# A change to a kernel

A Trainium2 kernel in raw Bass. Each change is traced through the code before it is run; then its result is given, and at the end why.

## The inputs

From the reference program:

~~~python
kernel_name = 'mk_adaln_attn_ffn_d1_seqx_r4_448bc6'
~~~

The reference program's inputs, by name, type and shape:

~~~text
x: float32 [32, 64, 1024]
itok_B_3_7: int32 [32]
itok_B_6_15: int32 [32]
L0_cond_weight: float32 [8, 1024, 1024]
L0_attn_w_qkv: float32 [3072, 1024]
L0_attn_q_ln_w: float32 [1024]
L0_attn_q_ln_b: float32 [1024]
L0_attn_k_ln_w: float32 [1024]
L0_attn_k_ln_b: float32 [1024]
L0_attn_w_out: float32 [1024, 1024]
L0_cond2_base_weight: float32 [1024, 1024]
L0_cond2_base_bias: float32 [1024]
L0_cond2_lora_A_w: float32 [32, 16, 1024]
L0_cond2_lora_B_w: float32 [32, 1024, 16]
L0_ffn_W: float32 [1024, 1024]
L0_ffn_b: float32 [1024]
L0_ffn_A: float32 [64, 1024]
L0_ffn_B: float32 [1024, 64]
L0_ffn_gate_w: float32 [4, 1024]
L0_ffn_gate_b: float32 [4]
~~~

## The kernel

This version passes the check below. Parts that the changes do not touch are left out, as marked.

~~~python
from contextlib import ExitStack
from functools import partial
import numpy as np
import concourse.bass as bass
from concourse import mybir
ALU = mybir.AluOpType
ACT = mybir.ActivationFunctionType
AX_X = mybir.AxisListType.X
F32 = mybir.dt.float32
F32R = mybir.dt.float32r
I32 = mybir.dt.int32
P = 128
# ... lines 13 to 15 left out
QUARTERS = 4
RAW_SLOTS = 6
Q, K, V, O, G, F = range(6)
def adaln_attention_ffn(nc, x, ids_expert, ids_lora, w_cond, w_qkv, q_w, q_b, k_w, k_b, w_out,
                        w_base, b_base, lora_a, lora_b, w_ffn, b_ffn, ffn_a, ffn_b, gate_w, gate_b, out):
    B, S, D = x.shape
    E = w_cond.shape[0]
    KC = D // P
    NT = B * S // P
    PAIRS = NT // 2
    HEADS = 32
    DH = D // HEADS
    QO = D // QUARTERS
    OB = QO // P
    HC = KC // 2
    SQ = 32
    NB = P // SQ
    PASSES = 2 * QUARTERS
    STEPS = PASSES * NT
    PACK = 8
    RANK = lora_a.shape[1]
    N_LORA = lora_a.shape[0]
    MAXR = ffn_a.shape[0]
    NG = gate_w.shape[0]
    AG = MAXR + NG
    R2 = 2 * RANK
    FCH = (D + AG) // 3
# ... lines 43 to 49 left out
    assert OB == 2 and E * OB == NT and KC == 2 * HC
# ... lines 51 to 55 left out
    wc_rows = w_cond.rearrange("e (q ob p) (h i) -> q h e ob p i", q=QUARTERS, p=P, h=2)
    wq_rows = w_qkv[0:D, :].rearrange("(o p) (h i) -> o h p i", p=P, h=2)
    x_halves = x.rearrange("b s d -> (b s) d").rearrange("(t p) (h i) -> t h p i", p=P, h=2)
    w_rows = {Q: w_qkv[0:D, :], K: w_qkv[D:2 * D, :], V: w_qkv[2 * D:3 * D, :], O: w_out, G: w_ffn}
    base_cols = w_base.rearrange("(k p) (i n) -> i p k n", p=P, n=P)
    lora_b_rows = lora_b.rearrange("n (o p) r -> n p o r", p=P)
    ffn_b_rows = ffn_b.rearrange("(o p) r -> p o r", p=P)
# ... lines 63 to 69 stand in the diff
    b_d = nc.dram_tensor("b_d", (FW,), F32).ap()
    act_src = {Q: cT_d, K: cT_d, V: cT_d, O: tr_d[V], F: tr_d[O]}
    with ExitStack() as ctx:
        def sb(name, shape, dt=F32, scope=ctx):
            return scope.enter_context(nc.sbuf_tensor(name, shape, dt))
        def sem(name):
            return ctx.enter_context(nc.semaphore(name))
        def sem2(name):
            return [sem(f"{name}{u}") for u in range(2)]
        ident = sb("ident", [P, P])
        ids_sb = sb("ids_sb", [1, 2 * B], I32)
        ids_pack = sb("ids_pack", [1, B // PACK], I32)
        ln_cols = sb("ln_cols", [P, 4, KC * NB])
# ... lines 83 to 88 left out
        cond = ExitStack()
        wc = [sb(f"wc{h}", [P, E, HC, 2, QO], F32R, cond) for h in range(2)]
        x_st = sb("x_st", [P, 3, HC, 2, 2, S], F32R, cond)
        over_w = sb("over_w", [P, 2 * KC * (D + FX) + HEADS * S - 4 * E * HC * QO - 3 * HC * 2 * P], F32, cond)
        x_in = sb("x_in", [P, 3, HC, P], F32, cond)
        over_act = sb("over_act", [P, 5 * D - 3 * HC * P], F32, cond)
        x_tr = sb("x_tr", [P, 3, HC, P], F32, cond)
# ... lines 96 to 102 stand in the diff
        w0_hi = sb("w0_hi", [P, KC, D], F32R, early)
        w0_lo = sb("w0_lo", [P, KC, D], F32R, early)
        alibi = sb("alibi", [P, HEADS, S], F32, early)
# ... lines 106 to 118 left out
        w_hi = {Q: w0_hi, K: w1_hi, V: w0_hi, O: w1_hi, G: wg_hi, F: w1_hi}
        w_lo = {Q: w0_lo, K: w1_lo, V: w0_lo, O: w1_lo, G: wg_lo, F: w1_lo}
        act_raw = sb("act_raw", [P, 2, KC, P])
# ... lines 122 to 156 left out
        wps = [bank("wps0"), bank("wps1")]
        xps = [bank(f"xps{n}") for n in range(4)]
        acc3 = [acc[0], acc[1], wps[0]]
        ids_packed = sem("ids_packed")
        ids_in, ident_ready, cols_in, cols_scaled, consts_ready = (
            sem(n) for n in ("ids_in", "ident_ready", "cols_in", "cols_scaled", "consts_ready"))
        x_loaded, xT_stored, xT_loaded = ([sem(f"{n}{r}") for r in range(3)] for n in ("x_loaded", "xT_stored", "xT_loaded"))
        x_turned = sem("x_turned")
# ... lines 165 to 173 stand in the diff
        acc_done = [sem2(f"acc_done{c}_") for c in range(3)]
        acc_free = [sem(f"acc_free{c}") for c in range(3)]
        stats_step, var_ready, std_ready, ln_scaled = (sem(n) for n in ("stats_step", "var_ready", "std_ready", "ln_scaled"))
        nat_ready, turned, tr_ready, tr_stored = (sem2(n) for n in ("nat_ready", "turned", "tr_ready", "tr_stored"))
        q_loaded, k_loaded, scores_done, scores_biased, max_ready, shifted, exp_ready, sum_ready, rsum_ready, probs_ready, pT_done = (
            sem(n) for n in ("q_loaded", "k_loaded", "scores_done", "scores_biased", "max_ready", "shifted",
                             "exp_ready", "sum_ready", "rsum_ready", "probs_ready", "pT_done"))
        pT_ready, pT_used = sem2("pT_ready"), sem2("pT_used")
        alibi_step, v_spread = sem("alibi_step"), sem("v_spread")
        res_loaded, out_stored = (sem2(n) for n in ("res_loaded", "out_stored"))
        mask_ready, bb_in, wb_loaded, bias_cleared, bias_add_in, bias_step, bias_col_ready, bias_stored, bias_row_in = (
            sem(n) for n in ("mask_ready", "bb_in", "wb_loaded", "bias_cleared", "bias_add_in", "bias_step",
                             "bias_col_ready", "bias_stored", "bias_row_in"))
        la_loaded, gl_loaded, fb_loaded = sem2("la_loaded"), sem2("gl_loaded"), sem2("fb_loaded")
        ident_r_ready, comb_hi, g_stored = (sem(n) for n in ("ident_r_ready", "comb_hi", "g_stored"))
        la_ready = sem("la_ready")
        u_done, u_masked, u_step, u_split, uT_done, u_ready = (
            sem(n) for n in ("u_done", "u_masked", "u_step", "u_split", "uT_done", "u_ready"))
        la_hi_ready, la_lo_ready = sem("la_hi_ready"), sem("la_lo_ready")
# ... lines 193 to 201 stand in the diff
                eng.sem_inc(counter, 1)
        def over_steps(main, tail):
            for i in range(STEPS):
                main(i)
                if i >= 2 and place(i - 2)[1]:
                    tail(i - 2)
        def place(i):
            n, t = divmod(i, NT)
            return n // 2, n % 2, t, t % 2
        def c_tiles(i):
            q, _, t, _ = place(i)
            return PAIRS * q + t // 2
        def wc_blocks(i):
            n, t = divmod(i, NT)
            if t >= NT - 2:
                return ()
# ... lines 218 to 224 stand in the diff
                o, h = divmod(b, 2)
                return tuple(w[:, HC * h:HC * (h + 1), o * P:(o + 1) * P] for w in (w0_hi, w0_lo))
            e, ob = divmod(b, OB)
            return tuple(wc[n % 2][:, e, :, a, ob * P:(ob + 1) * P] for a in range(2))
        def over_phases(eng, before, main, prep, tail, mid):
            for p in (Q, K, V, O):
# ... lines 231 to 240 left out
                if p != O:
# ... lines 242 to 260 left out
        def over_last(eng, main, tail):
# ... lines 262 to 267 left out
            with eng.Fori(0, PAIRS - 2) as j:
                pair(j)
            pair(PAIRS - 2)
            main(NT - 1, PAIRS - 1, 1)
            tail(NT - 2, PAIRS - 1, 0)
            tail(NT - 1, PAIRS - 1, 1)
        def uses(p, i):
            return PAIRS * min(p, G) + (GT // 2 if p == F else 0) + i
        def tiles_before(p):
            return NT * min(p, G) + (GT if p == F else 0)
# ... lines 278 to 284 stand in the diff
            return slice(0, R2 + FCH) if c == 0 else slice(R2 + c * FCH, R2 + (c + 1) * FCH)
        def last_part(c, first=0, end=FCH):
            off = R2 if c == 0 else 0
            return acc3[c][:, off + first:off + end]
        def nothing(*_):
# ... lines 290 to 294 left out
        def _(sp):
# ... lines 296 to 298 left out
            def load_columns(n):
                with nc.allow_non_contiguous_dma(reason="layer norm weights by square"):
                    for a in range(NB):
                        sp.dma_start(ln_cols[a * SQ:(a + 1) * SQ, n, :],
                                     (q_w, q_b, k_w, k_b)[n].rearrange("(m j) -> j m", j=SQ)).then_inc(cols_in, 16)
            def load_squares(dst, rows, loaded):
                for b, part in enumerate(rows):
                    sp.dma_start(dst[b * SQ:(b + 1) * SQ, :].rearrange("i (k a j) -> i k a j", k=KC, a=NB), part).then_inc(loaded, 16)
            def load_block(g):
# ... lines 308 to 312 left out
                rows = wq_rows[b // 2, b % 2, :, :] if n == PASSES else wc_rows[n // 2, n % 2, b // OB, b % OB, :, :]
                sp.dma_start(wc_raw[:, g % RAW_SLOTS, :, :].rearrange("p k n -> p (k n)"), rows).then_inc(wc_loaded[g % RAW_SLOTS], 16)
            def load_x(i):
                if i >= 3:
                    sp.wait_ge(x_turned, i - 2)
                _, h, t, _ = place(i)
                sp.dma_start(x_in[:, i % 3, :, :].rearrange("p k n -> p (k n)"), x_halves[t, h, :, :]).then_inc(x_loaded[i % 3], 16)
            def store_xT(i):
                _, h, t, u = place(i)
                sp.wait_ge(x_copied[u], i // 2 + 1)
                sp.dma_start(xT_d[t, :, HC * h:HC * (h + 1), :], x_tr[:, i % 3, :, :]).then_inc(xT_stored[i % 3], 16)
            def load_xT(i):
# ... lines 325 to 337 stand in the diff
                if i + 4 < 2 * NT:
                    load_x(i + 4)
                if i + 2 < 2 * NT:
                    store_xT(i + 2)
                if 2 * NT <= i + 5 < STEPS:
                    load_xT(i + 5)
                for g in wc_blocks(i):
                    load_block(g + RAW_SLOTS)
                if 0 <= i - 3 * NT < 4:
                    load_columns(i - 3 * NT)
                if i == STEPS - NT:
                    load_w(K, 0)
                if i == STEPS - 8:
                    for w in range(2):
                        load_act(Q, w, 0, w)
            def load_w(p, b):
                if not (p == K and isinstance(b, int) and b == 0):
# ... lines 355 to 358 left out
                elif p == O:
                    for g in range(4):
                        src = w_out.rearrange("n (c g d) -> n g c d", g=4, d=DH)[bass.ds(b * P, P), g, :, :]
                        sp.dma_start(w_raw[:, g * KC * DH:(g + 1) * KC * DH].rearrange("p (c d) -> p c d", d=DH), src).then_inc(w_loaded, 16)
                else:
                    squares = w_rows[p][bass.ds(b * P, P), :].rearrange("(a i) (k b j) -> b i k a j", i=SQ, k=KC, j=SQ)
                    load_squares(w_raw[:, :], [squares[n, :, :, :, :] for n in range(NB)], w_loaded)
            def load_act(p, t, i, u):
                sp.wait_ge(act_lo_ready[u], uses(p, i))
                if p == Q and isinstance(t, int) and t < 2:
                    sp.wait_ge(x_turned, 2 * NT)
                    sp.wait_ge(cT_stored[u], 16 * (PAIRS * (QUARTERS - 1) + 1) + 1)
                if p == O:
                    sp.wait_ge(tr_stored[u], 16 * (uses(V, i) + 1) + 1)
                if p == F:
                    sp.wait_ge(tr_stored[u], 16 * (uses(O, i) + 1) + 1)
                if p == G:
                    if t in COLUMN_TILES:
                        sp.dma_start(act_raw[:, u, :, :], base_cols[COLUMN_TILES[t], :, :, :]).then_inc(act_loaded[u], 16)
                        return
                    for n in range(P // RANK):
                        adapter = sp.value_load(ids_sb[0:1, bass.ds(B + P // RANK * ADAPTER_TILES[t] + n, 1)], min_val=0, max_val=N_LORA - 1)
# ... lines 381 to 388 stand in the diff
            def turned_tile(src, t):
                squares = src[bass.ds(t, 1), :, :].rearrange("o (a j) (k b i) -> b j (o k) a i", j=SQ, k=KC, i=SQ)
                return [squares[n, :, :, :, :] for n in range(NB)]
            def load_lora_a(t):
                adapters = [sp.value_load(ids_sb[0:1, bass.ds(B + 2 * t + s, 1)], min_val=0, max_val=N_LORA - 1) for s in range(2)]
                if isinstance(t, int) and t == 0:
                    for w in range(2):
                        sp.wait_ge(tr_stored[w], 16 * uses(O, PAIRS) + 1)
                else:
                    sp.wait_ge(la_ready, t)
                for s, n in enumerate(adapters):
                    squares = lora_a[bass.ds(n, 1), :, :].rearrange("a r (k b j) -> b (a r) k j", b=NB, j=SQ)
                    for b in range(NB):
                        sp.dma_start(la_sq[b * SQ + s * RANK:b * SQ + (s + 1) * RANK, :, :], squares[b, :, :, :]).then_inc(la_loaded[s], 16)
# ... lines 403 to 426 left out
            def spread_bias():
                sp.wait_ge(bias_stored, 32)
                for w in range(2):
                    sp.wait_ge(tr_stored[w], 16 * uses(O, PAIRS) + 1)
# ... lines 431 to 497 left out
            def tail(p, t, i, u):
                sp.wait_ge(tr_ready[u], uses(p, i) + 2)
                dst = (tr_d[p][bass.ds(t, 1), :, :, :].rearrange("a p k n -> p (a k n)") if p == V
                       else tr_d[p][bass.ds(t, 1), :, :].rearrange("a p d -> p (a d)"))
                sp.dma_start(dst, tr_sb[:, 1 if p == V else u, :, :].rearrange("p k n -> p (k n)")).then_inc(tr_stored[u], 16)
            def tail_last(t, i, u):
                sp.wait_ge(acc_free[2], GT + t + 2)
# ... lines 505 to 518 left out
            for u in range(2):
                sp.wait_ge(cT_stored[u], 16 * QUARTERS * PAIRS + 1)
            over_phases(sp, nothing, main, prep, tail, nothing)
            over_combine(sp, main_combine, tail)
            over_last(sp, main_last, tail_last)
            for u in range(2):
                sp.wait_ge(out_stored[u], 16 * PAIRS + 1)
                sp.wait_ge(tr_stored[u], 16 * PAIRS * 4 + 1)
# ... lines 527 to 529 left out
        def _(pe):
            start(pe, from_one_pe)
            pe.wait_ge(ident_ready, 2)
            def turn_x(i):
# ... lines 534 to 559 stand in the diff
                if s == 0 and i >= 2:
                    pe.wait_ge(c_summed, 2 * i - 2)
                for k in range(HC):
                    for a in range(2):
                        last = nc.tensor.matmul(acc[u][:, s * QO:(s + 1) * QO], x_st[:, i % 3, k, s, :, :].rearrange("p a n -> p (a n)"),
                                                wc[h][:, bass.ds(e, 1), k, a, :].rearrange("p e n -> p (e n)"),
                                                start=(k == 0 and a == 0), stop=(k == HC - 1 and a == 1))
                if s:
                    last.then_inc(cpair_done, 1)
            def step(i):
                nonlocal packed
                if i + 2 < 2 * NT:
                    turn_x(i + 2)
                if 2 * i % PACK == 0:
                    pe.reg_mov(word, packs[2 * i % B // PACK])
                    packed = pe.snap(word, min_val=0, max_val=E ** PACK - 1)
# ... lines 576 to 582 stand in the diff
                    if s < len(late):
                        turn_block(late[s])
            packed = None
            word = pe.alloc_register("word")
            for g in range(NT):
                turn_block(g)
                if g in (NT // 2, NT // 2 + 2):
                    turn_x((g - NT // 2) // 2)
# ... lines 591 to 597 stand in the diff
                rows = AG if isinstance(b, int) and b == KC else P
                extra = 16 if rows == AG else 0
                pe.wait_ge(w_loaded, 16 * loads(p, b) + extra)
                raw = w_raw[0:rows, :]
                for h in range(2):
                    pe.wait_ge(w_lo_ready[h], blocks(p, b))
                    for k in range(4):
                        last = nc.tensor.transpose(wps[h][:, k * P:k * P + rows],
                                                   raw[:, (4 * h + k) * P:(4 * h + k + 1) * P], ident[0:rows, 0:rows])
                    last.then_inc(w_turned[h], 1)
            def turn_u(t, step):
                if step == 6:
                    pe.wait_ge(u_split, t + 1)
                    nc.tensor.transpose(wps[1][:, P:2 * P], u_parts[:, :, :].rearrange("p a r -> p (a r)"), ident[:, :]).then_inc(uT_done, 1)
            def turn_gated(t, step):
                if step == 10:
                    pe.wait_ge(a_ready, 2 * t + 2)
                    nc.tensor.transpose(wps[1][:, 0:P], a_parts[:, :, :].rearrange("p a r -> p (a r)"), ident[:, :]).then_inc(aT_done, 1)
# ... lines 616 to 620 left out
            def turn_ffn_b():
                for w in range(2):
                    pe.wait_ge(fb_loaded[w], 16)
                    pe.wait_ge(tr_ready[w], uses(O, PAIRS) + 1)
                for r in range(2):
                    for o in range(4):
                        last = nc.tensor.transpose(xps[2 + r][:, o * P:(o + 1) * P], ffn_b_nat[:, 4 * r + o, :], ident[:, :])
                last.then_inc(fb_turned, 1)
            def scores_all(t, i, u):
                pe.wait_ge(q_loaded, 16 * NB * (t + 1))
                pe.wait_ge(k_loaded, 16 * NB * (t + 1))
                if isinstance(t, int) and t == 0:
                    for w in range(2):
                        pe.wait_ge(tr_ready[w], uses(V, 0) + 1)
                else:
                    pe.wait_ge(scores_biased, 4 * t + 1)
                    for w in range(2):
                        pe.wait_ge(pT_ready[w], 2 * t + 1)
                for half in range(2):
                    if half and not (isinstance(t, int) and t == 0):
                        pe.wait_ge(tr_ready[1 - u], uses(V, i + u) + 1)
                    for c in range(KC):
                        for g in (2 * half, 2 * half + 1):
                            rows = slice(DH * g, DH * g + DH)
                            for s in range(2):
                                last = nc.tensor.matmul(xps[g][s * S:(s + 1) * S, c * S:(c + 1) * S],
                                                        q_in[rows, c, s * S:(s + 1) * S], k_in[rows, c, s * S:(s + 1) * S],
                                                        start=True, stop=True)
                            if c == KC - 1:
                                last.then_inc(scores_done, 1)
            def turn_probs(t, g):
                pe.wait_ge(probs_ready, 4 * t + g + 1)
                pe.wait_ge(pT_ready[g % 2], 2 * t + g // 2 + 1)
                for n in range(4):
                    h = 8 * g + 2 * n
                    last = nc.tensor.transpose(xps[g % 2][:, n * P:(n + 1) * P],
                                               scores[:, h:h + 2, :].rearrange("p h k -> p (h k)"), ident[:, :])
                last.then_inc(pT_done, 1)
# ... lines 659 to 662 left out
            def products(p, u, c, dst, cols, close, between=nothing):
                done = 0
                for k in range(KC):
                    for n, (a, w) in enumerate(((act_hi, w_hi[p]), (act_hi, w_lo[p]), (act_lo, w_hi[p]))):
                        last = nc.tensor.matmul(dst, a[:, u, k, :], w[:, k, cols], start=(k == 0 and n == 0),
# ... lines 668 to 671 left out
                return last
            def main(p, t, i, u):
# ... lines 674 to 676 left out
                if p == V and not (isinstance(t, int) and t == 0):
                    late = (t - 1, i + u - 1, 1 - u)
                if p == O and isinstance(t, int) and t == 0:
                    late = (NT - 1, PAIRS - 1, 1)
                if late:
# ... lines 682 to 690 stand in the diff
                pe.wait_ge(act_hi_ready[u], uses(G, i) + 1)
                pe.wait_ge(act_lo_ready[u], uses(G, i) + 1)
                if t == 0:
                    pe.wait_ge(ident_r_ready, 1)
                n = COLUMN_TILES.get(t, 0)
                for c in range(3):
                    pe.wait_ge(acc_free[c], (NT * G if c < 2 else 0) + t + 1)
                    first, end = (max(c * FCH, min((c + 1) * FCH, AG + m * P)) for m in (n, n + 1))
                    plain = t not in COLUMN_TILES or first == end
                    last = products(G, u, c, acc3[c][:, 0:FCH], slice(c * FCH, (c + 1) * FCH), True)
                    if not plain:
                        last = nc.tensor.matmul(acc3[c][:, first - c * FCH:end - c * FCH], ident_r[:, :],
                                                ident_r[:, first - AG - n * P:end - AG - n * P],
                                                start=False, stop=True, skip_group_check=True)
                    last.then_inc(acc_done[c][u], 1)
                    if t == GT - 1 and c == 1:
                        turn_ffn_b()
            def main_last(t, i, u):
                pe.wait_ge(act_hi_ready[u], uses(F, i) + 1)
                pe.wait_ge(act_lo_ready[u], uses(F, i) + 1)
# ... lines 711 to 714 left out
                for c in range(3):
                    pe.wait_ge(acc_free[c], (tiles_before(F) if c < 2 else GT) + t + 1)
                    cols = last_cols(c)
                    between = partial((nothing, turn_u, turn_gated)[c], t)
                    last = products(F, u, c, acc3[c][:, 0:cols.stop - cols.start], cols, True, between)
                    if c == 0:
                        last.then_inc(u_done, 1)
# ... lines 722 to 730 left out
                for c in range(3):
                    first = AG if c == 0 else 0
                    for n, w in enumerate((fb_hi, fb_lo)):
                        last = nc.tensor.matmul(last_part(c, first), aT_st[:, :], w[:, 0, c * FCH + first - AG:(c + 1) * FCH - AG],
                                                start=False, stop=(n == 1), skip_group_check=True)
                    last.then_inc(acc_done[c][u], 1)
# ... lines 737 to 739 left out
            def tail(p, t, i, u):
                if p == V:
                    pe.wait_ge(v_spread, t + 1)
                    pe.wait_ge(tr_ready[1 - u], uses(V, i + u) + 1)
                    def weigh_v(g):
                        pe.wait_ge(pT_ready[g % 2], 2 * t + g // 2 + 2)
                        for s in range(2):
                            for n in range(4):
                                hp = 4 * g + n
                                col = hp // 2 % 4 * P + s * S
                                last = nc.tensor.matmul(xps[2 + hp // 8][S * (hp % 2):S * (hp % 2) + S, col:col + S],
                                                        v_bd[:, s, hp, :], pT_sb[:, g % 2, n, s * S:(s + 1) * S], start=True, stop=True)
                        last.then_inc(pT_used[g % 2] if g < 3 else turned[u], 1)
# ... lines 753 to 756 left out
            over_phases(pe, before, main, prep, tail, nothing)
            before(G)
            over_combine(pe, main_combine, tail)
            over_last(pe, main_last, nothing)
        @block.scalar
# ... lines 762 to 772 stand in the diff
                if n >= 2 and b == 0:
                    act.wait_ge(cpair_done, NT * (n - 1))
                nc.scalar.activation(wc_place(g)[0], wc_bank(g)[:, :].rearrange("p (k n) -> p k n", k=HC), ACT.Copy).then_inc(wc_hi_ready, 1)
            def x_hi(i):
                u = i % 2
                if i < 2 * NT:
                    act.wait_ge(x_turned, i + 1)
                    src = xps[2 + u][:, :].rearrange("p (k s n) -> p k s n", s=2, n=S)
                else:
                    act.wait_ge(xT_loaded[i % 3], 16 * len(range(2 * NT + (i - 2 * NT) % 3, i + 1, 3)))
                    src = x_tr[:, i % 3, :, :].rearrange("p k (s n) -> p k s n", s=2)
                if i >= 3:
                    act.wait_ge(cpair_done, i - 2)
                nc.scalar.activation(x_st[:, i % 3, :, :, 0, :], src, ACT.Copy).then_inc(xs_hi_ready, 1)
                if i < 2 * NT and u == 0:
                    if i >= 3:
                        act.wait_ge(xT_stored[i % 3], 16 * (i // 3))
                    nc.scalar.activation(x_tr[:, i % 3, :, :].rearrange("p k n -> p (k n)"), xps[2][:, :], ACT.Copy).then_inc(x_copied[0], 1)
            def low_half(i):
                u = i % 2
                act.wait_ge(cpair_done, i + 1)
                if i >= 1:
                    act.wait_ge(c_summed, 2 * i)
                nc.scalar.activation(c_low[:, :], acc[u][S:P, :], ACT.Copy).then_inc(c_low_ready, 1)
            def step(i):
                if i + 2 < STEPS:
                    x_hi(i + 2)
                late = wc_blocks(i)
                for g in late[:1]:
                    block_hi(g)
                low_half(i)
                for g in late[1:]:
                    block_hi(g)
                if i == STEPS - 3:
                    split_act(Q, 0, 0, 0)
            def split_w(p, b):
# ... lines 809 to 813 left out
                for h in range(2):
                    act.wait_ge(w_turned[h], blocks(p, b) + 1)
                    cols = slice(0, AG) if last_block else bass.ds(off + b * P, P)
                    nc.scalar.activation(w_hi[p][:, 4 * h:4 * h + 4, cols],
                                         wps[h][:, :].rearrange("p (k n) -> p k n", k=4)[:, :, 0:n], ACT.Copy).then_inc(w_hi_ready[h], 1)
# ... lines 819 to 884 left out
            def before_last():
                act.wait_ge(fb_turned, 1)
                for r in range(2):
                    nc.scalar.activation(fb_hi[:, 0, r * 512:(r + 1) * 512], xps[2 + r][:, :], ACT.Copy).then_inc(fb_hi_ready, 1)
            def main_last(t, i, u):
# ... lines 890 to 897 left out
                act.wait_ge(acc_free[2], GT + t + 1)
                nc.scalar.activation(aT_st[:, :], wps[1][:, 0:P], ACT.Copy).then_inc(aT_ready, 1)
            def prep(p, b):
                split_w(p + 1, b)
            def tail(p, t, i, u):
# ... lines 903 to 906 left out
                act.wait_ge(turned[u], uses(p, i) + 2)
                act.wait_ge(tr_stored[1 - u], 16 * uses(p, i + u) + 1)
                for h in range(2):
                    last = nc.scalar.activation(tr_sb[:, 1, 4 * h:4 * h + 4, :].rearrange("p k n -> p (k n)"), xps[2 + h][:, :], ACT.Copy)
                last.then_inc(tr_ready[u], 1)
            def mid(p, t, i, u):
# ... lines 913 to 916 left out
                else:
                    act.wait_ge(turned[1 - u], uses(V, i + u) + 1)
                for c in range(2):
                    act.wait_ge(acc_free[c], NT * V + t + 2)
                heads = v_nat[:, :].rearrange("p (a two g d) -> p g a two d", two=2, g=4, d=DH)
                for s in range(2):
                    pairs = v_bd[:, s, :, :].rearrange("p (g m) d -> p g m d", g=4)
                    for two in range(2):
                        last = nc.scalar.activation(pairs[two * S:(two + 1) * S, :, :, two * DH:(two + 1) * DH],
                                                    heads[s * S:(s + 1) * S, :, :, two, :], ACT.Copy)
                last.then_inc(v_spread, 1)
            nc.scalar.activation(std_rstd[:, 0:1], eps_col[:, 0:1], ACT.Copy)
            for g in range(NT):
# ... lines 930 to 938 stand in the diff
            over_last(act, main_last, nothing)
        @block.vector
        def _(dve):
            start(dve, from_one_dve)
# ... lines 943 to 948 left out
            def block_lo(g):
                dve.wait_ge(wc_hi_ready, g + 1)
                hi, lo = wc_place(g)
# ... lines 952 to 957 stand in the diff
                        dve.wait_ge(x_copied[0], i // 2 + 1)
# ... lines 959 to 965 stand in the diff
                    nc.vector.tensor_copy(x_tr[:, i % 3, :, :].rearrange("p k n -> p (k n)"), xps[3][:, :]).then_inc(x_copied[1], 1)
            def add_halves(i, s):
                q, h, t, u = place(i)
                dve.wait_ge(c_low_ready, i + 1)
                if h:
                    dve.wait_ge(c_turned[u], c_tiles(i) + 1)
                    dst = c_sum[s * S:(s + 1) * S, u, :]
                else:
                    if q:
# ... lines 975 to 980 stand in the diff
            def step(i):
                if i + 2 < STEPS:
                    x_lo(i + 2)
                late = wc_blocks(i)
                for g in late[:1]:
                    block_lo(g)
                for s in range(2):
                    add_halves(i, s)
                for g in late[1:]:
                    block_lo(g)
                if i == STEPS - 2:
                    first_act_lo()
            for g in range(NT):
# ... lines 994 to 1004 stand in the diff
                for h in range(2):
                    dve.wait_ge(w_hi_ready[h], blocks(p, b) + 1)
                    cols = slice(0, AG) if last_block else bass.ds(off + b * P, P)
                    nc.vector.tensor_tensor(w_lo[p][:, 4 * h:4 * h + 4, cols],
                                            wps[h][:, :].rearrange("p (k n) -> p k n", k=4)[:, :, 0:n],
                                            w_hi[p][:, 4 * h:4 * h + 4, cols].bitcast(F32), ALU.subtract).then_inc(w_lo_ready[h], 1)
            def clip_v(t, i, u, c):
                if not (isinstance(t, int) and t == 0):
                    dve.wait_ge(v_spread, t)
                else:
                    dve.wait_ge(tr_stored[0], 16 * uses(V, 0) + 1)
                dve.wait_ge(acc_done[c][u], uses(V, i) + 1)
                nc.vector.tensor_scalar(v_nat[:, c * 512:(c + 1) * 512], acc[c][:, :], CLIP, -CLIP, ALU.min, ALU.max).then_inc(acc_free[c], 1)
            def bias_max(t, g):
                n, part = 4 * t + g, scores[:, 8 * g:8 * g + 8, :]
                dve.wait_ge(scores_done, n + 1)
                nc.vector.tensor_tensor(part, xps[g][:, :].rearrange("p (h k) -> p h k", k=S), alibi[:, 8 * g:8 * g + 8, :], ALU.add).then_inc(scores_biased, 1)
                dve.wait_ge(scores_biased, n + 2)
# ... lines 1023 to 1031 left out
            def softmax(t, clip):
                if isinstance(t, int) and t == 0:
                    dve.wait_ge(alibi_step, HEADS + 5)
                    for w in range(2):
                        dve.wait_ge(tr_ready[w], uses(V, 0) + 1)
                        dve.wait_ge(turned[w], uses(V, 0) + 1)
# ... lines 1038 to 1047 left out
            def turn_out(p, i, u):
                dve.wait_ge(tr_stored[u], 16 * uses(p, i) + 1)
                nc.vector.transpose(tr_sb[:, u, :, :].rearrange("p k n -> p (k n)"), nat[:, u, :]).then_inc(turned[u], 1)
                if p == O:
                    dve.wait_ge(turned[u], uses(p, i) + 2)
                    dve.sem_inc(tr_ready[u], 1)
            def turn_w(p, b):
                dve.wait_ge(w_loaded, 16 * loads(p, b))
                for h in range(2):
                    dve.wait_ge(w_lo_ready[h], blocks(p, b))
                    nc.vector.transpose(wps[h][:, :], w_raw[:, h * 512:(h + 1) * 512]).then_inc(w_turned[h], 1)
            def main(p, t, i, u):
                if p in (Q, K) and u == 1 and not (isinstance(t, int) and t == NT - 1):
                    turn_w(p + 1, i + 1)
                if p in (Q, K):
                    n = NT * p + t
                    dve.wait_ge(turned[u], uses(p, i) + 1)
# ... lines 1065 to 1073 stand in the diff
                        dve.wait_ge(acc_free[c], n + 2)
                        nc.vector.bn_stats(bn_st[:, c, :], nat[:, u, c * 512:(c + 1) * 512]).then_inc(stats_step, 1)
                    dve.wait_ge(stats_step, 3 * n + 2)
# ... lines 1077 to 1082 left out
                    nc.vector.tensor_scalar(nat[:, u, :], nat[:, u, :], mean_var[:, 0:1], std_rstd[:, 1:2],
                                            ALU.subtract, ALU.mult).then_inc(nat_ready[u], 1)
# ... lines 1085 to 1087 left out
                    for n, op in enumerate((ALU.mult, ALU.add)):
                        dve.wait_ge(turned[u] if n == 0 else ln_scaled, (uses(p, i) + 2) if n == 0 else NT * p + t + 1)
                        col = ln_cols[:, 2 * p + n, :].unsqueeze(2).to_broadcast([P, KC * NB, SQ])
                        nc.vector.tensor_tensor(squares, squares, col, op).then_inc(tr_ready[u] if n else ln_scaled, 1)
# ... lines 1092 to 1099 left out
                if p == O and isinstance(t, int) and t == NT - 1:
                    for w in range(2):
                        dve.wait_ge(turned[w], uses(V, PAIRS) + 1)
                    nc.vector.tensor_copy(ident_r[:, :], ident[:, :]).then_inc(ident_r_ready, 1)
                if p == O:
                    dve.wait_ge(turned[u], uses(p, i) + 1)
                    if isinstance(t, int) and t == 0:
                        dve.wait_ge(turned[1], uses(O, 0) + 1)
                    dve.wait_ge(res_loaded[u], 16 * i + 16)
                    for c in range(2):
                        dve.wait_ge(acc_done[c][u], uses(p, i) + 1)
                        part = (slice(None), u, slice(c * 512, (c + 1) * 512))
                        nc.vector.tensor_tensor(nat[part], acc[c][:, :], aux[part], ALU.add).then_inc(acc_free[c], 1)
                    if isinstance(t, int) and t == 0:
                        dve.wait_ge(v_spread, NT)
                    for c in range(2):
                        dve.wait_ge(acc_free[c], NT * O + t + 2)
# ... lines 1117 to 1175 left out
            def main_last(t, i, u):
# ... lines 1177 to 1183 left out
                for c in range(3):
                    dve.wait_ge(acc_done[c][u], (uses(F, 0) if c < 2 else GT // 2) + i + 1)
                    first = AG if c == 0 else 0
                    nc.vector.tensor_tensor(nat[:, u, c * FCH + first - AG:(c + 1) * FCH - AG], last_part(c, first),
                                            bias_row[:, c * FCH + first:(c + 1) * FCH], ALU.add).then_inc(acc_free[c], 1)
            def gates(t):
# ... lines 1190 to 1195 left out
                nc.vector.tensor_scalar(gate[:, 1, :], ag[:, MAXR:AG], gate[:, 0, 0:1], None, ALU.subtract).then_inc(gate_step, 1)
# ... lines 1197 to 1211 left out
                nc.vector.tensor_tensor(a_parts[:, 1, :].bitcast(F32R), a_msk[:, :], a_parts[:, 0, :], ALU.subtract).then_inc(a_ready, 1)
# ... lines 1213 to 1216 left out
            over_phases(dve, nothing, main, prep, nothing, nothing)
            over_combine(dve, main_combine, nothing)
            dve.wait_ge(mask_ready, 3)
            before_last()
            over_last(dve, main_last, nothing)
        @block.gpsimd
        def _(pool):
            nc.gpsimd.memset(ident[:, :], 0.0).then_inc(ident_ready, 1)
            nc.gpsimd.memset(eps_col[:, :], LN_EPS).then_inc(consts_ready, 1)
            pool.wait_ge(ident_ready, 1)
            nc.gpsimd.affine_select(out=ident[:, :], in_=ident[:, :], compare_op=ALU.not_equal, fill=1.0, base=0,
                                    pattern=[[-1, P]], channel_multiplier=1).then_inc(ident_ready, 1)
            def add_parts(i):
                q, h, t, u = place(i)
                if not h:
# ... lines 1232 to 1238 stand in the diff
            def build_alibi(part):
                if part == 0:
                    nc.gpsimd.memset(v_bd[:, :, :, :], 0.0).then_inc(alibi_step, 1)
# ... lines 1242 to 1257 left out
            def shift(t):
                for g in range(4):
                    part = scores[:, 8 * g:8 * g + 8, :]
                    pool.wait_ge(max_ready, 4 * t + g + 1)
                    nc.gpsimd.tensor_tensor(part, part, smax[:, 8 * g:8 * g + 8].unsqueeze(2).to_broadcast([P, 8, S]), ALU.subtract).then_inc(shifted, 1)
            def main(p, t, i, u):
# ... lines 1264 to 1273 left out
                if p == K and isinstance(t, int) and t in (0, NT - 3):
                    pool.wait_ge(act_lo_ready[1 - u], uses(K, i + u) + 1)
                    build_alibi({0: 3, NT - 3: 4}[t])
            def main_combine(t, i, u):
                if t + 1 < GT:
                    split_act(G, i + u, 1 - u)
                else:
                    split_act(F, 0, 0)
                if t == 0:
                    for w in range(2):
                        pool.wait_ge(tr_ready[w], uses(V, 0) + 1)
                    nc.gpsimd.memset(u_mask, 0.0).then_inc(mask_ready, 1)
                    pool.wait_ge(mask_ready, 1)
                    for n in range(2):
                        nc.gpsimd.memset(u_mask[n * S:(n + 1) * S, n * RANK:(n + 1) * RANK], 1.0).then_inc(mask_ready, 1)
                    pool.wait_ge(mask_ready, 3)
# ... lines 1290 to 1296 stand in the diff
_INS = ["x", "itok_B_3_7", "itok_B_6_15", "L0_cond_weight", "L0_attn_w_qkv", "L0_attn_q_ln_w", "L0_attn_q_ln_b",
        "L0_attn_k_ln_w", "L0_attn_k_ln_b", "L0_attn_w_out", "L0_cond2_base_weight", "L0_cond2_base_bias",
        "L0_cond2_lora_A_w", "L0_cond2_lora_B_w", "L0_ffn_W", "L0_ffn_b", "L0_ffn_A", "L0_ffn_B",
# ... lines 1300 to 1315 left out
~~~

## The check

Each version is built for the chip and then run in the instruction-level simulator with its race detector on. The run must end, and the outputs must be finite and agree with the reference within bounds. A version can fail by a data race, a semaphore race, a deadlock, NaN or inf, wrong values, a read of memory that it has not written, or a refusal by the build. The simulator fills memory that was never written with NaN and refuses most reads of bytes that still belong to an earlier tile. The race detector takes semaphore waits and drains, with what follows from them, as order. Queue order serves between TensorE's matmuls and transposes, except in the row-tile case below; on another engine it does not order a compute instruction's write after an earlier compute instruction's read, whatever the distance. It also counts as data races, when nothing orders them, two engines on one PSUM bank and 32-partition quadrant, reads included; two matmuls from different row tiles of one tiling mode into one bank and quadrant; and two Pool instructions in which different Q7 cores both read or both write the same 16 partitions, the cores being counted from each operand's start partition. A wait on an engine's compute instruction covers its earlier compute instructions. Most reads of SBUF or PSUM bytes last written under another tensor's name are refused, padding included.

## Change 1, to the kernel above

~~~diff
--- before.py
+++ after.py
@@ -63,7 +63,7 @@
     def dram(name, chunked):
         return nc.dram_tensor(name, (NT, P, KC, P) if chunked else (NT, P, D), F32).ap()
     xT_d = dram("xT_d", True)
-    cT_d = dram("cT_d", True)
+    cT_d = dram("cT_d", False)
     tr_d = {Q: dram("qT_d", False), K: dram("kT_d", False), V: dram("attT_d", True),
             O: dram("x1T_d", False)}
     g_d = nc.dram_tensor("g_d", (NT, R2, 2, FW), F32).ap()
@@ -96,7 +96,7 @@
         c_part = sb("c_part", [P, NT, QO], F32, cond)
         wc_raw = sb("wc_raw", [P, RAW_SLOTS, HC, P], F32, cond)
         c_sum = sb("c_sum", [P, 2, QO], F32, cond)
-        cT_sb = sb("cT_sb", [P, 2, OB, P], F32, cond)
+        cT_sb = sb("cT_sb", [P, 2, QO], F32, cond)
         c_low = sb("c_low", [S, 2 * QO], F32, cond)
         cond.close()
         early = ExitStack()
@@ -165,9 +165,9 @@
         x_copied = sem2("x_copied")
         wc_loaded = [sem(f"wc_loaded{r}") for r in range(RAW_SLOTS)]
         wc_turned, wc_hi_ready, wc_lo_ready = (sem(n) for n in ("wc_turned", "wc_hi_ready", "wc_lo_ready"))
-        xs_hi_ready, xs_lo_ready, cpair_done, c_low_ready, c_summed = (
-            sem(n) for n in ("xs_hi_ready", "xs_lo_ready", "cpair_done", "c_low_ready", "c_summed"))
-        c_ready, c_turned, cT_ready, cT_stored = (sem2(n) for n in ("c_ready", "c_turned", "cT_ready", "cT_stored"))
+        xs_hi_ready, cpair_done, c_low_ready, c_summed = (
+            sem(n) for n in ("xs_hi_ready", "cpair_done", "c_low_ready", "c_summed"))
+        xs_lo_ready, c_ready, c_turned, cT_stored = (sem2(n) for n in ("xs_lo_ready", "c_ready", "c_turned", "cT_stored"))
         w_loaded = sem("w_loaded")
         w_turned, w_hi_ready, w_lo_ready = (sem2(n) for n in ("w_turned", "w_hi_ready", "w_lo_ready"))
         act_loaded, act_hi_ready, act_lo_ready = (sem2(n) for n in ("act_loaded", "act_hi_ready", "act_lo_ready"))
@@ -193,9 +193,9 @@
         fb_turned, fb_hi_ready, fb_lo_ready = (sem(n) for n in ("fb_turned", "fb_hi_ready", "fb_lo_ready"))
         ag_done, ag_ready, gate_step, gate_exp, a_ready, aT_done, aT_ready = (
             sem(n) for n in ("ag_done", "ag_ready", "gate_step", "gate_exp", "a_ready", "aT_done", "aT_ready"))
-        from_one_pe = [*turned, *c_turned, *pT_used]
-        from_one_act = [*cT_ready, *tr_ready, *pT_ready]
-        from_one_dve = [*acc_free, scores_biased]
+        from_one_pe = [*turned, *pT_used]
+        from_one_act = [*tr_ready, *pT_ready]
+        from_one_dve = [*acc_free, *c_turned, scores_biased]
         from_one_sp = [*cT_stored, *tr_stored, *out_stored]
         def start(eng, counters):
             for counter in counters:
@@ -218,7 +218,7 @@
             first = NT * (n + 1) + (2 * t if t < 2 else t + 2)
             return (first, first + 1) if t < 2 else (first,)
         def wc_bank(g):
-            return (xps[0], xps[1], wps[1])[g % 3]
+            return (xps[0], xps[1], wps[1], wps[0])[g % 4]
         def wc_place(g):
             n, b = divmod(g, NT)
             if n == PASSES:
@@ -278,7 +278,8 @@
         def acts_in(p, i, u):
             last = GT if p == F else 2 * i + u if p == G else -1
             adapters = sum(t % 2 == u and t <= last for t in ADAPTER_TILES)
-            return 16 * (uses(p, i) + 1 + (P // RANK - 1) * adapters + ((NB - 1) * (i + 1) if p == F else 0))
+            return 16 * (uses(p, i) + 1 + (P // RANK - 1) * adapters + (NB - 1) * (PAIRS * 3 if p >= O else uses(p, i) + 1)
+                     + ((NB - 1) * (i + 1) if p == F else 0))
         def blocks(p, b):
             return KC * (p - 1) + b
         def last_cols(c):
@@ -325,13 +326,13 @@
                 if i < 2 * NT + 3:
                     for r in range(3):
                         sp.wait_ge(xT_stored[r], 16 * ((i - 1 - r) // 3 if i - 3 < 2 * NT else 0))
-                sp.wait_ge(xs_lo_ready, i - 2)
+                sp.wait_ge(xs_lo_ready[1 - i % 2], (i - 3) // 2 + 1)
                 _, h, t, _ = place(i)
                 sp.dma_start(x_tr[:, i % 3, :, :], xT_d[t, :, HC * h:HC * (h + 1), :]).then_inc(xT_loaded[i % 3], 16)
             def store_c(i):
                 q, _, t, u = place(i)
-                sp.wait_ge(cT_ready[u], c_tiles(i) + 2)
-                sp.dma_start(cT_d[t, :, OB * q:OB * q + OB, :], cT_sb[:, u, :, :]).then_inc(cT_stored[u], 16)
+                sp.wait_ge(c_turned[u], c_tiles(i) + 2)
+                sp.dma_start(cT_d[t, :, QO * q:QO * (q + 1)], cT_sb[:, u, :]).then_inc(cT_stored[u], 16)
             def step(i):
                 if i >= 3 and place(i - 3)[1]:
                     store_c(i - 3)
@@ -381,8 +382,8 @@
                         sp.dma_start(act_raw[:, u, :, n * RANK:(n + 1) * RANK],
                                      lora_b_rows[bass.ds(adapter, 1), :, :, :].rearrange("a p o r -> p (a o) r")).then_inc(act_loaded[u], 16)
                     return
-                if p == F:
-                    load_squares(act_raw[:, u, :, :].rearrange("p k n -> p (k n)"), turned_tile(tr_d[O], t), act_loaded[u])
+                if p in (Q, K, V, F):
+                    load_squares(act_raw[:, u, :, :].rearrange("p k n -> p (k n)"), turned_tile(act_src[p], t), act_loaded[u])
                     return
                 sp.dma_start(act_raw[:, u, :, :].rearrange("p k n -> p (k n)"),
                              act_src[p][bass.ds(t, 1), :, :, :].rearrange("a p k n -> p (a k n)")).then_inc(act_loaded[u], 16)
@@ -534,26 +535,18 @@
                 u = i % 2
                 pe.wait_ge(x_loaded[i % 3], 16 * (i // 3 + 1))
                 if i >= 2:
-                    pe.wait_ge(xs_lo_ready, i - 1)
+                    pe.wait_ge(xs_lo_ready[u], i // 2)
                     pe.wait_ge(x_copied[u], i // 2)
                 for k in range(HC):
                     last = nc.tensor.transpose(xps[2 + u][:, k * P:(k + 1) * P], x_in[:, i % 3, k, :], ident[:, :])
                 last.then_inc(x_turned, 1)
             def turn_block(g):
                 pe.wait_ge(wc_loaded[g % RAW_SLOTS], 16 * (g // RAW_SLOTS + 1))
-                if g >= 3:
-                    pe.wait_ge(wc_lo_ready, g - 2)
+                if g >= 4:
+                    pe.wait_ge(wc_lo_ready, g - 3)
                 for k in range(HC):
                     last = nc.tensor.transpose(wc_bank(g)[:, k * P:(k + 1) * P], wc_raw[:, g % RAW_SLOTS, k, :], ident[:, :])
                 last.then_inc(wc_turned, 1)
-            def turn_c(i):
-                u = i % 2
-                pe.wait_ge(c_ready[u], c_tiles(i) + 1)
-                pe.wait_ge(cT_ready[u], c_tiles(i) + 1)
-                pe.wait_ge(cT_ready[1 - u], c_tiles(i) + u + 1)
-                for ob in range(OB):
-                    last = nc.tensor.transpose(wps[0][:, u * QO + ob * P:u * QO + (ob + 1) * P], c_sum[:, u, ob * P:(ob + 1) * P], ident[:, :])
-                last.then_inc(c_turned[u], 1)
             def expert_products(i, s, packed):
                 _, h, t, u = place(i)
                 e = packed // E ** ((2 * t + s) % PACK) % E
@@ -576,7 +569,7 @@
                 if i % NT == 0:
                     pe.wait_ge(wc_lo_ready, i + NT)
                 pe.wait_ge(xs_hi_ready, i + 1)
-                pe.wait_ge(xs_lo_ready, i + 1)
+                pe.wait_ge(xs_lo_ready[i % 2], i // 2 + 1)
                 late = wc_blocks(i)
                 for s in range(2):
                     expert_products(i, s, packed)
@@ -591,7 +584,7 @@
                 if g == NT // 2:
                     pe.wait_ge(ids_packed, PACK)
                     packs = [pe.value_load(ids_pack[0:1, n:n + 1], min_val=0, max_val=E ** PACK - 1) for n in range(B // PACK)]
-            over_steps(step, turn_c)
+            over_steps(step, nothing)
             pe.wait_ge(wc_lo_ready, NT * (PASSES + 1))
             pe.wait_ge(c_summed, 2 * STEPS)
             def turn_w(p, b):
@@ -682,9 +675,6 @@
                     scores_all(*late)
                 for c in range(2):
                     pe.wait_ge(acc_free[c], NT * p + t + 1)
-                    if p == Q and isinstance(t, int) and t == 0 and c == 1:
-                        turn_c(STEPS - 2)
-                        turn_c(STEPS - 1)
                     between = partial(turn_early, late[0]) if late and c else nothing
                     products(p, u, c, acc[c][:, :], slice(c * 512, (c + 1) * 512), True, between).then_inc(acc_done[c][u], 1)
             def main_combine(t, i, u):
@@ -762,11 +752,6 @@
         def _(act):
             start(act, from_one_act)
             act.wait_ge(consts_ready, 1)
-            def copy_c(i):
-                u = i % 2
-                act.wait_ge(c_turned[u], c_tiles(i) + 2)
-                act.wait_ge(cT_stored[u], 16 * c_tiles(i) + 1)
-                nc.scalar.activation(cT_sb[:, u, :, :].rearrange("p o n -> p (o n)"), wps[0][:, u * QO:(u + 1) * QO], ACT.Copy).then_inc(cT_ready[u], 1)
             def block_hi(g):
                 n, b = divmod(g, NT)
                 act.wait_ge(wc_turned, g + 1)
@@ -930,9 +915,7 @@
                 block_hi(g)
                 if g in (NT // 2, NT // 2 + 2):
                     x_hi((g - NT // 2) // 2)
-            over_steps(step, copy_c)
-            for i in range(STEPS - 2, STEPS):
-                copy_c(i)
+            over_steps(step, nothing)
             over_phases(act, nothing, main, prep, tail, mid)
             over_combine(act, main_combine, tail)
             before_last()
@@ -952,6 +935,8 @@
                 nc.vector.tensor_tensor(lo, wc_bank(g)[:, :].rearrange("p (k n) -> p k n", k=HC), hi.bitcast(F32), ALU.subtract).then_inc(wc_lo_ready, 1)
             def x_lo(i):
                 u = i % 2
+                if i >= 2 * NT and u:
+                    return
                 dve.wait_ge(xs_hi_ready, i + 1)
                 if i < 2 * NT:
                     if u == 0:
@@ -959,7 +944,7 @@
                     src = xps[2 + u][:, :].rearrange("p (k s n) -> p k s n", s=2, n=S)
                 else:
                     src = x_tr[:, i % 3, :, :].rearrange("p k (s n) -> p k s n", s=2)
-                nc.vector.tensor_tensor(x_st[:, i % 3, :, :, 1, :], src, x_st[:, i % 3, :, :, 0, :].bitcast(F32), ALU.subtract).then_inc(xs_lo_ready, 1)
+                nc.vector.tensor_tensor(x_st[:, i % 3, :, :, 1, :], src, x_st[:, i % 3, :, :, 0, :].bitcast(F32), ALU.subtract).then_inc(xs_lo_ready[u], 1)
                 if i < 2 * NT and u == 1:
                     if i >= 3:
                         dve.wait_ge(xT_stored[i % 3], 16 * (i // 3))
@@ -975,6 +960,11 @@
                         dve.wait_ge(c_ready[u], c_tiles(i) - PAIRS + 1)
                     dst = c_part[s * S:(s + 1) * S, t, :]
                 nc.vector.tensor_tensor(dst, acc[u][0:S, s * QO:(s + 1) * QO], c_low[:, s * QO:(s + 1) * QO], ALU.add).then_inc(c_summed, 1)
+            def turn_c(i):
+                u = i % 2
+                dve.wait_ge(c_ready[u], c_tiles(i) + 1)
+                dve.wait_ge(cT_stored[u], 16 * c_tiles(i) + 1)
+                nc.vector.transpose(cT_sb[:, u, :], c_sum[:, u, :]).then_inc(c_turned[u], 1)
             def first_act_lo():
                 dve.wait_ge(act_hi_ready[0], 1)
                 nc.vector.tensor_tensor(act_lo[:, 0, :, :], act_raw[:, 0, :, :], act_hi[:, 0, :, :].bitcast(F32), ALU.subtract).then_inc(act_lo_ready[0], 1)
@@ -994,11 +984,11 @@
                 block_lo(g)
                 if g in (NT // 2, NT // 2 + 2):
                     x_lo((g - NT // 2) // 2)
-            over_steps(step, nothing)
+            over_steps(step, turn_c)
             dve.wait_ge(cols_in, 64 * NB)
             nc.vector.tensor_scalar(ln_cols[:, 0:2, :], ln_cols[:, 0:2, :], SCALE, None, ALU.mult).then_inc(cols_scaled, 1)
             for w in range(2):
-                dve.wait_ge(c_ready[w], QUARTERS * PAIRS)
+                turn_c(STEPS - 2 + w)
             def split_w(p, b):
                 last_block = isinstance(b, int) and b == KC
                 n, off = (AG, 0) if last_block else (P, AG if p == G else 0)
@@ -1065,9 +1055,6 @@
                     for c in range(2):
                         dve.wait_ge(acc_done[c][u], uses(p, i) + 1)
                         nc.vector.tensor_scalar(nat[:, u, c * 512:(c + 1) * 512], acc[c][:, :], CLIP, -CLIP, ALU.min, ALU.max).then_inc(acc_free[c], 1)
-                    if p == Q and isinstance(t, int) and t == 0:
-                        for w in range(2):
-                            dve.wait_ge(cT_ready[w], QUARTERS * PAIRS + 1)
                     if isinstance(t, int) and t == 0:
                         turn_w(p + 1, 0)
                     for c in range(2):
@@ -1232,7 +1219,17 @@
                     return
                 pool.wait_ge(c_summed, 2 * i + 2)
                 nc.gpsimd.tensor_tensor(c_sum[:, u, :], c_sum[:, u, :], c_part[:, t, :], ALU.add).then_inc(c_ready[u], 1)
-            over_steps(add_parts, nothing)
+            def x_lo(i):
+                pool.wait_ge(xs_hi_ready, i + 1)
+                if i == 2 * NT + 1:
+                    pool.wait_ge(xs_lo_ready[1], NT)
+                src = x_tr[:, i % 3, :, :].rearrange("p k (s n) -> p k s n", s=2)
+                nc.gpsimd.tensor_tensor(x_st[:, i % 3, :, :, 1, :], src, x_st[:, i % 3, :, :, 0, :].bitcast(F32), ALU.subtract).then_inc(xs_lo_ready[1], 1)
+            def step(i):
+                if 2 * NT <= i + 2 < STEPS and i % 2:
+                    x_lo(i + 2)
+                add_parts(i)
+            over_steps(step, nothing)
             def split_act(p, i, u):
                 pool.wait_ge(act_hi_ready[u], uses(p, i) + 1)
                 nc.gpsimd.tensor_tensor(act_lo[:, u, :, :], act_raw[:, u, :, :], act_hi[:, u, :, :].bitcast(F32), ALU.subtract).then_inc(act_lo_ready[u], 1)
@@ -1290,7 +1287,8 @@
             def main_last(t, i, u):
                 if not (isinstance(t, int) and t == NT - 1):
                     split_act(F, i + u, 1 - u)
-            pool.wait_ge(xs_lo_ready, STEPS)
+            for w in range(2):
+                pool.wait_ge(xs_lo_ready[w], STEPS // 2)
             over_phases(pool, nothing, main, nothing, nothing, nothing)
             over_combine(pool, main_combine, nothing)
             over_last(pool, main_last, nothing)
~~~

### Trace

1. The hunks in order.
 - `cT_d` becomes (NT, P, D), and `cT_sb` becomes [P, 2, QO] at the same size.
 - `xs_lo_ready` becomes a pair, `cT_ready` is gone, and `c_turned` moves from PE's start list to DVE's.
 - `wc_bank` rotates over four banks, with `wps[0]` new.
 - `acts_in` counts four DMAs for each Q, K and V tile.
 - `load_xT` waits on one parity of `xs_lo_ready`, and `store_c` waits on `c_turned`.
 - `load_act` uses `load_squares` for Q, K, V and F.
 - PE: `turn_x`, `turn_block` and the step waits change, `turn_c` is removed, and the two late `turn_c` calls in Q are removed.
 - ACT: `copy_c` is removed.
 - DVE: `x_lo` skips late odd steps, `turn_c` is added as a vector transpose and passed as the tail, two final `turn_c` calls are added, and the `cT_ready` wait in Q is removed.
 - Pool: it gets `x_lo` for the late odd steps, and its closing wait covers both parities.

2. Layout of the c tiles. The Trainium skill's VectorE page says the DVE transpose turns 32x32 blocks independently. So `cT_sb[32a+j, 32m+i] = c_sum[32a+i, 32m+j]`, with m = 4k+b inside the row. `turned_tile` reads `(a j) (k b i) -> b j (o k) a i`, so partition 32b+j, column (k, a, i) receives token 32a+i, feature 128k+32b+j. That is the transposed activation that the matmul takes as its stationary operand. Quarter q lands at columns QO*q, which is chunk 2q onward. The layout is right.

3. `acts_in`. Q, tile pair 0: 16*(1 + 3*1) = 64, and four DMAs give 64. V, last pair: uses+1 = 3*PAIRS, giving 16*4*3*PAIRS = 192*PAIRS, which is right. O, i=0: 16*(3*PAIRS+1+9*PAIRS) = 192*PAIRS+16, right for one plain DMA. G keeps the constant 9*PAIRS, and F adds (NB-1)*(i+1) as before. The counts agree.

4. Bank rotation. Block 4 reuses the bank of block 0 and waits `wc_lo_ready` >= 1; block 7 reuses that of block 3 and waits >= 4. The low-half read follows `wc_hi_ready`, so both readers are finished. Could `wps[0]` still be in use when DVE's `turn_w(K, 0)` writes it? DVE first waits `acc_done[c][0]` in Q, which PE reaches only after `pe.wait_ge(wc_lo_ready, NT * (PASSES + 1))`. Every block's read is therefore behind it, so this closes.

5. The `xs_lo_ready` pair. Even steps increment [0] on DVE. Odd steps below 2*NT increment [1] on DVE, NT times; later odd ones increment [1] on Pool. The handover has `pool.wait_ge(xs_lo_ready[1], NT)` at i = 2*NT+1, so two engines never count at once. PE's step i waits i//2+1 of its parity: step 0 needs 1, step 1 needs 1, step STEPS-1 needs STEPS/2. `load_xT(i)` needs step i-3, of parity 1-i%2, count (i-3)//2+1. This matches.

6. The new Pool instructions. `x_lo` reads `x_tr` and `x_st` in SBUF and writes `x_st` in SBUF, so no PSUM operand reaches GpSimd. Its source is filled before `xs_hi_ready`, because ACT waits `xT_loaded` first. The slot of `x_st` was freed by ACT's wait on `cpair_done`, which comes before `xs_hi_ready`. Legal and ordered.

7. `c_turned` start value and counts. DVE's `start` adds 1 to each. `store_c` for the first tile, c_tiles = 0, waits >= 2, which is start plus one transpose. `turn_c` waits `cT_stored[u]` >= 16*c_tiles+1: the first tile needs 1 (the SP start), the second needs 17. Those values match.

8. Where does `turn_c` stand in DVE's program order against the waits on `c_turned`? `over_steps` reads `main(i)` and then `if i >= 2 and place(i - 2)[1]: tail(i - 2)`. So `turn_c(i-2)` is issued after the whole of `step(i)`. `step(i)` calls `add_halves(i, s)`, which in the second half pass (h = 1) keeps `dve.wait_ge(c_turned[u], c_tiles(i) + 1)`.

9. By hand, q = 0, h = 1.
 - i = NT: t=0, u=0, c_tiles = 0, wait `c_turned[0]` >= 1. The start value meets it. The tail for NT-2 has h = 0, so there is none.
 - i = NT+1: t=1, u=1, c_tiles = 0, wait `c_turned[1]` >= 1. Met. The tail index NT-1 has h = 0, again none.
 - i = NT+2: t=2, u=0, c_tiles = 1, wait `c_turned[0]` >= 2. So far `c_turned[0]` is 1. The increment to 2 belongs to `turn_c(NT)`, which DVE issues only after `step(NT+2)` ends.

10. Could another engine supply that increment? The old supplier was PE's `turn_c`, whose place after PE's own `step(NT+2)` did not hold PE, because PE did not wait on `c_turned`. That function is removed. ACT and Pool never touch `c_turned`; SP only waits on it. The one remaining source is DVE's transpose and DVE's start. DVE waits on an instruction behind itself in its own in-order queue.

11. Consequences. DVE never adds the halves of step NT+2, so `c_summed` stays at 2*(NT+2). PE stops at step NT+4, where `c_summed` >= 2*i-2 = 2*NT+6 is needed. Pool, ACT and SP then stall too. No schedule avoids this, since all values are fixed in Python and the steps are unrolled.

12. Remaining places. At the end of conditioning, `turn_c(STEPS - 2 + w)` would let SP's last `store_c` calls bring `cT_stored` to its final 16*QUARTERS*PAIRS+1, so SP's closing wait has enough increments. Whether later buffers overlay `c_sum` depends on left-out allocations, and that point is reached only after the stall.

13. Weighing: layout, counts, bank rotation and the Pool handover hold. The DVE self-wait at step NT+2 is certain, and it comes early in the run. The forecast is a hang there, before any output is compared.

Verdict before the run: it deadlocks (chance of passing: 3 in 100).

### Result

The version deadlocked.

~~~text
DeadlockException: Deadlock detected!
simulate(): machine quiescent with 19 timeline(s) still parked — deadlock:
  core 0 I-226: parked on SemWait { wait: SyncWait { sync_type: semaphore, id: 135, ant_name: Some("c_turned0"), wait_mode: sem_ge_imm, wait_value: Some(2), wait_reg: None }, receive_overhead_ns: 0 }
  core 0 I-23397: parked on SemWait { wait: SyncWait { sync_type: semaphore, id: 130, ant_name: Some("c_summed"), wait_mode: sem_ge_imm, wait_value: Some(38), wait_reg: None }, receive_overhead_ns: 8 }
  core 0 I-25291: parked on SemWait { wait: SyncWait { sync_type: semaphore, id: 135, ant_name: Some("c_turned0"), wait_mode: sem_ge_imm, wait_value: Some(2), wait_reg: None }, receive_overhead_ns: 7 }
  core 0 I-27965: parked on SemWait { wait: SyncWait { sync_type: semaphore, id: 130, ant_name: Some("c_summed"), wait_mode: sem_ge_imm, wait_value: Some(38), wait_reg: None }, receive_overhead_ns: 35 }
[cut]
~~~

## Trying a fix

Steps 8 to 10 found it: the cut message's two waits for `c_turned0` >= 2 fit `store_c(NT)` and `add_halves(NT + 2, 0)`, its `c_summed` >= 38 PE's step 20 with `NT` = 16. `turn_c(i - 2)` must precede DVE's `add_halves(i, s)`; its final reads also need a completion wait.

~~~diff
--- before.py
+++ after.py
@@ -975,4 +975,6 @@
                 for g in late[:1]:
                     block_lo(g)
+                if i >= 2 and place(i - 2)[1]:
+                    turn_c(i - 2)
                 for s in range(2):
                     add_halves(i, s)
@@ -985,9 +987,11 @@
                 if g in (NT // 2, NT // 2 + 2):
                     x_lo((g - NT // 2) // 2)
-            over_steps(step, turn_c)
+            over_steps(step, nothing)
             dve.wait_ge(cols_in, 64 * NB)
             nc.vector.tensor_scalar(ln_cols[:, 0:2, :], ln_cols[:, 0:2, :], SCALE, None, ALU.mult).then_inc(cols_scaled, 1)
             for w in range(2):
                 turn_c(STEPS - 2 + w)
+            for w in range(2):
+                dve.wait_ge(c_turned[w], QUARTERS * PAIRS + 1)
             def split_w(p, b):
                 last_block = isinstance(b, int) and b == KC
~~~

The transpose of step i-2 needs only Pool's sum of that step and SP's store of step i-4, both issuable by then, so the self-wait is met. The set of transposes is unchanged: `STEPS - 2` and `STEPS - 1` stay after the loop. The closing wait counts start plus all 32 transposes of each parity and protects `c_sum` before its bytes are reused. The remaining risk is a hidden race over left-out allocations or the new four-part activation loads. Chance of passing: 82 in 100.

The patched version passed the check.

The run confirms that the self-wait is gone and no later fault is flagged; the patched version was not run on a chip. Moving `turn_c` cures it. "final reads also need a completion wait" is not shown: it guesses at left-out allocations and may be surplus order. "SP's store of step i-4" is false at a later quarter's first two tiles: there it is the last store of that parity in the quarter before. It is false as well at the first quarter's first two tiles, which need only SP's start count. The printed waits suggest that calling `turn_c` first in `step` would also serve; that was not run.

## Why change 1 failed

The deciding rule comes from the code, with the Trainium skill's PSUM page stating that the VectorE queue is strict FIFO: an engine cannot meet a wait with an increment that stands behind it in its own queue.

In the kernel before the change the increment came from PE's tail `turn_c`. The tail's late place did no harm there, since PE does not wait on `c_turned`. A chip would hang as well (not run).

The trace in hindsight. Steps 8 to 10 decided it: the kept wait, the tail issued after `step(i)`, and DVE as sole remaining source of the increment. Step 11's arithmetic recounts correctly; the value 38, which two of the printed waits carry, also fits ACT's `low_half(19)` and Pool's `add_parts(18)`. The patched version keeps the layout, `acts_in`, bank rotation and Pool handover, and its pass settles those for the simulator only. Step 12's doubt over buffers laid on `c_sum` rested on left-out allocations; the patched version adds a wait on `c_turned` there, so its pass does not tell whether that place needed one.

To carry over. When a producer moves to the engine that already waits on its semaphore, compare issue positions on that queue: an increment that a wait needs and that no other engine supplies has to stand before it, including when a loop helper issues the producer as a delayed tail.
